# A change to a kernel

A Trainium2 kernel in Tile for eight cores. Each change is traced through the code before it is run; then its result is given, and at the end why.

## The inputs

From the reference program:

~~~python
kernel_name = 'mk_prb_d1_jaxref_r4_a6d52a'
~~~

The reference program's inputs, by name, type and shape, before any split over the cores:

~~~text
L0_attn_x: bfloat16 [1, 4096, 256]
L0_attn_Wq: bfloat16 [256, 256]
L0_attn_bq: bfloat16 [256]
L0_attn_Wk: bfloat16 [256, 256]
L0_attn_bk: bfloat16 [256]
L0_attn_Wv: bfloat16 [256, 256]
L0_attn_bv: bfloat16 [256]
L0_attn_Wo: bfloat16 [256, 256]
L0_attn_bo: bfloat16 [256]
L0_attn_gamma: bfloat16 [256]
L0_attn_beta: bfloat16 [256]
L0_attn_W1: bfloat16 [256, 1024]
L0_attn_b1: bfloat16 [1024]
L0_attn_W2: bfloat16 [1024, 256]
L0_attn_b2: bfloat16 [256]
L0_ffn_gate_w: bfloat16 [8, 256]
L0_ffn_gate_b: bfloat16 [8]
L0_ffn_up_w: bfloat16 [8, 816, 256]
L0_ffn_up_b: bfloat16 [8, 816]
L0_ffn_gp_w: bfloat16 [8, 816, 256]
L0_ffn_gp_b: bfloat16 [8, 816]
L0_ffn_down_w: bfloat16 [8, 256, 816]
L0_ffn_down_b: bfloat16 [8, 256]
~~~

## The kernel

This version passes the check below.

~~~python
from concourse.replica_groups import get_cc_xor_peer_info
import concourse.bass as bass
from concourse import mybir
from concourse.dve_ops import TENSOR_MUL_SAT, TENSOR_TENSOR_REDUCE_ADD_MIN
FP = mybir.dt.float32
BF = mybir.dt.bfloat16
I32 = mybir.dt.int32
I16 = mybir.dt.int16
U32 = mybir.dt.uint32
ACT = mybir.ActivationFunctionType
ALU = mybir.AluOpType
AX = mybir.AxisListType
ENG = mybir.EngineType
NEG = -1e30
BIG = 3.0e38
def input_shard_spec():
    return {}
def kernel(tc, ins, outs):
    nc = tc.nc
    x = ins["L0_attn_x"][0]
    out = outs[0][0]
    D, T, E, F, FF = 256, 512, 8, 816, 1024
    scale = 32.0 ** -0.5
    why = "the core index is in range(8)"
    with tc.sbuf_pool(name="const", bufs=1) as cp, \
         tc.sbuf_pool(name="work", bufs=2) as wp, \
         tc.psum_pool(name="psS", bufs=2) as psS, \
         tc.psum_pool(name="psA", bufs=2) as psA, \
         tc.psum_pool(name="psM", bufs=4) as psM:
        def ps(pool=psM):
            return pool.tile([128, 512], FP, name="mm", tag="mm")
        def psb(pool=psM):
            return pool.tile([128, 1024], BF, name="mmb", tag="mm")
        ident = cp.tile([128, 128], BF, name="ident")
        nc.gpsimd.memset(ident[:], 0.0)
        nc.gpsimd.affine_select(out=ident[:], in_=ident[:], compare_op=ALU.not_equal, fill=1.0,
                                base=0, pattern=[[-1, 128]], channel_multiplier=1)
        mhalf = cp.tile([128, 8], FP, name="mhalf")
        nc.gpsimd.memset(mhalf[:], -0.5)
        pid_s = nc.sync.partition_id()
        own = cp.tile([128, 4, D], BF, name="x_own")
        halo = cp.tile([128, D], BF, name="x_halo")
        lstart = nc.s_assert_within(pid_s * T - (pid_s > 0) * 64, 0, 4032, skip_runtime_bounds_check_because=why)
        rstart = nc.s_assert_within(pid_s * T + T - (pid_s > 6) * 64, 0, 4032, skip_runtime_bounds_check_because=why)
        nc.sync.dma_start(out=own[:], in_=x[bass.ds(pid_s * T, T), :].rearrange("(t p) d -> p t d", p=128))
        nc.sync.dma_start(out=halo[0:64, :], in_=x[bass.ds(lstart, 64), :])
        nc.sync.dma_start(out=halo[64:128, :], in_=x[bass.ds(rstart, 64), :])
        W = {}
        def load_w(n):
            W[n] = cp.tile([128, 2, D], BF, name=n)
            nc.sync.dma_start(out=W[n][:], in_=ins["L0_attn_" + n][:, :].rearrange("(k p) n -> p k n", p=128))
        for n in ("Wk", "Wq", "Wv"):
            load_w(n)
        w1 = cp.tile([128, 2, FF], BF, name="w1")
        w2 = cp.tile([128, 8, D], BF, name="w2")
        two = "(a b) -> a b"
        RQ, RK, RV, RGW, NA = 0, 2, 4, 6, 22
        rowa = cp.tile([NA, 128], BF, name="rowa")
        for at, n, src in ((RGW, 16, ins["L0_ffn_gate_w"][:, :].rearrange("e (k b) -> (e k) b", b=128)),
                           (RK, 2, ins["L0_attn_bk"][:].rearrange(two, b=128)),
                           (RQ, 2, ins["L0_attn_bq"][:].rearrange(two, b=128)),
                           (RV, 2, ins["L0_attn_bv"][:].rearrange(two, b=128))):
            nc.scalar.dma_start(out=rowa[at:at + n, :], in_=src)
        gbb = cp.tile([128, 1, E], BF, name="gbb")
        nc.scalar.dma_start(out=gbb[:, 0, :], in_=ins["L0_ffn_gate_b"][None, :].broadcast_to([128, E]))
        gT, uT, dT = [], [], []
        dL = cp.tile([128, E, D], BF, name="dL")
        for e in range(E):
            g = cp.tile([128, 2, F], BF, name=f"gT{e}")
            u = cp.tile([128, 2, F], BF, name=f"uT{e}")
            d = cp.tile([128, 6, D], BF, name=f"dT{e}")
            nc.sync.dma_start_transpose(out=g[:], in_=ins["L0_ffn_gp_w"][e])
            nc.sync.dma_start_transpose(out=u[:], in_=ins["L0_ffn_up_w"][e])
            if e == 0:
                load_w("Wo")
                nc.sync.dma_start_transpose(out=dL[:].rearrange("p e d -> p (e d)").rearrange("p (o n) -> p o n", o=1),
                                            in_=ins["L0_ffn_down_w"][:, :, 688:816].rearrange("e d f -> (e d) f"))
            nc.sync.dma_start_transpose(out=d[:], in_=ins["L0_ffn_down_w"][e][:, 0:768])
            gT.append(g); uT.append(u); dT.append(d)
            if e == 1:
                nc.sync.dma_start(out=w1[:], in_=ins["L0_attn_W1"][:, :].rearrange("(k p) n -> p k n", p=128))
                nc.sync.dma_start(out=w2[:], in_=ins["L0_attn_W2"][:, :].rearrange("(k p) n -> p k n", p=128))
        wq, wk, wv, wo = W["Wq"], W["Wk"], W["Wv"], W["Wo"]
        def down_w(e, m, k):
            return dT[e][:, m, k * 128:(k + 1) * 128] if m < 6 else dL[:, e, k * 128:(k + 1) * 128]
        ones = cp.tile([128, 128], BF, name="ones")
        nc.vector.memset(ones[:], 1.0)
        zero = cp.tile([128, 128], BF, name="zero")
        nc.vector.memset(zero[:], 0.0)
        tri = cp.tile([128, 128], BF, name="tri")
        nc.vector.memset(tri[:], 1.0)
        masks = cp.tile([128, 3, 256], BF, name="masks")
        nc.vector.memset(masks[:], 0.0)
        tab = cp.tile([128, 9, 64], BF, name="tab")
        nc.vector.memset(tab[:], 0.0)
        nc.vector.memset(tab[:, 0, :], NEG)
        nc.vector.memset(tab[:, 8, :], NEG)
        pid_v = nc.gpsimd.partition_id()
        for i in range(3):
            nc.gpsimd.affine_select(out=masks[:, i, :], in_=masks[:, i, :], compare_op=ALU.is_ge, fill=NEG,
                                    base=0, pattern=[[1, 256]], channel_multiplier=-1)
            nc.gpsimd.affine_select(out=masks[:, i, :], in_=masks[:, i, :], compare_op=ALU.is_ge, fill=NEG,
                                    base=128, pattern=[[-1, 256]], channel_multiplier=1)
            if i == 0:
                nc.gpsimd.tensor_tensor(out=masks[:, 0, 0:64], in0=masks[:, 0, 0:64],
                                        in1=tab[:, bass.ds(pid_v, 1), :], op=ALU.add)
        def ln_stats(src, n, nm):
            st = wp.tile([128, n, 6], FP, name="st" + nm)
            mv = wp.tile([128, n, 2], FP, name="mv" + nm)
            for i in range(n):
                nc.vector.bn_stats(out=st[:, i, :], in_=src(i))
            for i in range(n):
                nc.vector.bn_aggr(out=mv[:, i, :], in_=st[:, i, :])
            rs = wp.tile([128, n], FP, name="rs" + nm)
            nc.gpsimd.tensor_scalar(rs[:], mv[:, :, 1], 1e-5, None, ALU.add)
            nc.gpsimd.tensor_tensor(out=rs[:], in0=rs[:], in1=mhalf[:, 0:n], op=ALU.pow)
            return mv, rs
        with tc.high_priority():
            mv, rs = ln_stats(lambda i: own[:, i, :] if i < 4 else halo[:], 5, "1")
        xn = cp.tile([128, 5, D], BF, name="xn")
        for i in (4, 0, 1, 2, 3):
            src = own[:, i, :] if i < 4 else halo[:]
            nc.vector.tensor_scalar(xn[:, i, :], src, mv[:, i, 0:1], rs[:, i:i + 1], ALU.subtract, ALU.mult)
        nc.gpsimd.tensor_tensor(out=masks[:, 2, 192:256], in0=masks[:, 2, 192:256],
                                in1=tab[:, bass.ds(pid_v + 1, 1), :], op=ALU.add)
        nc.gpsimd.affine_select(out=tri[:], in_=tri[:], compare_op=ALU.is_ge, fill=0.0,
                                base=0, pattern=[[1, 128]], channel_multiplier=-1)
        iota8 = cp.tile([128, 1, E], FP, name="iota8")
        nc.gpsimd.iota(iota8[:], pattern=[[0, 1], [1, E]], base=0, channel_multiplier=0, allow_small_or_imprecise_dtypes=True)
        iotap = cp.tile([128, 1], FP, name="iotap")
        nc.gpsimd.iota(iotap[:], pattern=[[0, 1]], base=0, channel_multiplier=1, allow_small_or_imprecise_dtypes=True)
        iota = cp.tile([128, 1024], I16, name="iota")
        nc.gpsimd.iota(iota[:], pattern=[[1, 1024]], base=0, channel_multiplier=0)
        xT = cp.tile([128, 2, 512], BF, name="xT")
        for k in range(2):
            p = psb(psA)
            for t in range(4):
                nc.tensor.transpose(p[:, t * 128:(t + 1) * 128], own[:, t, k * 128:(k + 1) * 128], ident[:])
            nc.scalar.copy(xT[:, k, :], p[:, 0:512])
        cola = cp.tile([128, NA], FP, name="cola")
        colab = cp.tile([128, NA], BF, name="colab")
        p = psb(psA)
        nc.tensor.transpose(p[:, 0:NA], rowa[:], ident[0:NA, 0:NA])
        nc.vector.tensor_copy(cola[:], p[:, 0:NA])
        nc.vector.tensor_copy(colab[:], p[:, 0:NA])
        qb = cp.tile([128, 2], FP, name="qb")
        nc.vector.tensor_scalar(qb[:], cola[:, RQ:RQ + 2], scale, None, ALU.mult)
        gwT = colab[:, RGW:RGW + 16].rearrange("p (e k) -> p k e", k=2)
        pgate = ps(psA)
        for t in range(4):
            for k in range(2):
                nc.tensor.matmul(pgate[:, t * E:(t + 1) * E], xT[:, k, t * 128:(t + 1) * 128], gwT[:, k, :],
                                 start=k == 0, stop=k == 1)
        for k in range(2):
            nc.tensor.matmul(pgate[:, 32:40], ones[:], gwT[:, k, :], start=k == 0, stop=k == 1)
        xnT = cp.tile([128, 2, 640], BF, name="xnT")
        for k in range(2):
            p = psb()
            for t in range(4):
                nc.tensor.transpose(p[:, t * 128:(t + 1) * 128], xn[:, t, k * 128:(k + 1) * 128], ident[:])
            nc.tensor.transpose(p[:, 512:640], xn[:, 4, k * 128:(k + 1) * 128], ident[:])
            if k == 0:
                nc.vector.tensor_copy(xnT[:, k, 64:576], p[:, 0:512])
                nc.vector.tensor_copy(xnT[:, k, 0:64], p[:, 512:576])
                nc.vector.tensor_copy(xnT[:, k, 576:640], p[:, 576:640])
            else:
                nc.scalar.copy(xnT[:, k, 64:576], p[:, 0:512])
                nc.scalar.copy(xnT[:, k, 0:64], p[:, 512:576])
                nc.scalar.copy(xnT[:, k, 576:640], p[:, 576:640])
        qT = cp.tile([128, 2, 512], BF, name="qT")
        kT = cp.tile([128, 2, 640], BF, name="kT")
        for m in range(2):
            p = ps()
            for k in range(2):
                nc.tensor.matmul(p[:], wk[:, k, m * 128:(m + 1) * 128], xnT[:, k, 0:512], start=k == 0, stop=k == 1)
            nc.scalar.activation(kT[:, m, 0:512], p[:], ACT.Identity, bias=cola[:, RK + m:RK + m + 1])
            p = ps()
            for k in range(2):
                nc.tensor.matmul(p[:], wq[:, k, m * 128:(m + 1) * 128], xnT[:, k, 64:576], start=k == 0, stop=k == 1)
            nc.scalar.activation(qT[:, m, :], p[:], ACT.Identity, bias=qb[:, m:m + 1], scale=scale)
        v = cp.tile([128, 5, 8, 33], BF, name="v")
        nc.vector.memset(v[:, :, :, 32:33], 1.0)
        def late_keys():
            p = ps(psA)
            for m in range(2):
                for k in range(2):
                    nc.tensor.matmul(p[:, m * 128:(m + 1) * 128], wk[:, k, m * 128:(m + 1) * 128], xnT[:, k, 512:640],
                                     start=k == 0, stop=k == 1)
            for m in range(2):
                nc.scalar.activation(kT[:, m, 512:640], p[:, m * 128:(m + 1) * 128], ACT.Identity, bias=cola[:, RK + m:RK + m + 1])
        def values(j):
            p = ps(psA)
            for k in range(2):
                nc.tensor.matmul(p[:, 0:D], xnT[:, k, j * 128:(j + 1) * 128], wv[:, k, :], start=k == 0, stop=k == 1)
            nc.scalar.copy(v[:, j, :, 0:32], p[:, 0:D].rearrange("p (h d) -> p h d", h=8))
        lg = cp.tile([128, 4, E], FP, name="lg")
        G = cp.tile([128, 1, E], FP, name="G")
        nc.vector.tensor_copy(G[:, 0, :], pgate[:, 32:40])
        nc.vector.tensor_tensor(out=lg[:], in0=G[:].broadcast_to([128, 4, E]), in1=mv[:, 0:4, 0:1].broadcast_to([128, 4, E]), op=ALU.mult)
        nc.vector.tensor_tensor(out=lg[:], in0=pgate[:, 0:32].rearrange("p (t e) -> p t e", t=4), in1=lg[:], op=ALU.subtract)
        rs3 = rs[:].rearrange("p (t o) -> p t o", o=1)[:, 0:4, :]
        nc.vector.tensor_tensor(out=lg[:], in0=lg[:], in1=rs3.broadcast_to([128, 4, E]), op=ALU.mult)
        nc.vector.tensor_tensor(out=lg[:], in0=lg[:], in1=gbb[:].broadcast_to([128, 4, E]), op=ALU.add)
        top = cp.tile([128, 4, 8], FP, name="top")
        idx = cp.tile([128, 4, 8], U32, name="idx")
        for t in range(4):
            nc.vector.max(out=top[:, t, :], in_=lg[:, t, :])
        for t in range(4):
            nc.vector.max_index(idx[:, t, :], top[:, t, :], lg[:, t, :])
        idf = cp.tile([128, 4, 2], FP, name="idf")
        nc.vector.tensor_copy(idf[:], idx[:, :, 0:2])
        M = cp.tile([128, 2, 4, E], FP, name="M")
        L = cp.tile([128, 2, 4, E], FP, name="L")
        i8 = iota8[:].broadcast_to([128, 4, E])
        for r in range(2):
            ir = idf[:, :, r:r + 1].broadcast_to([128, 4, E])
            nc.vector.tensor_tensor(out=M[:, r], in0=i8, in1=ir, op=ALU.is_equal)
            nc.vector.tensor_tensor(out=L[:, r], in0=i8, in1=ir, op=ALU.is_gt)
        sel = cp.tile([128, 2, 4, E], BF, name="sel")
        nc.vector.tensor_tensor(out=sel[:, 0], in0=M[:, 0], in1=M[:, 1], op=ALU.add)
        nc.vector.tensor_tensor(out=sel[:, 1], in0=L[:, 0], in1=L[:, 1], op=ALU.add)
        p = ps(psA)
        pos_ps = p[:, 0:32].rearrange("p (t e) -> p t e", t=4)
        nc.tensor.matmul(p[:, 0:32], tri[:], sel[:, 0].rearrange("p t e -> p (t e)"), start=True, stop=False, skip_group_check=True)
        for s in range(1, 4):
            nc.tensor.matmul(p[:, s * E:32], ones[:], sel[:, 0, 0:4 - s].rearrange("p t e -> p (t e)"),
                             start=False, stop=s == 3, skip_group_check=True)
        p2 = ps(psA)
        for r in range(2):
            for t in range(4):
                nc.tensor.matmul(p2[:, r * E:(r + 1) * E], ones[:], sel[:, r, t, :], start=t == 0, stop=t == 3)
        cnt = cp.tile([128, 2, E], I32, name="cnt")
        nc.vector.tensor_scalar(cnt[:, 0, :], p2[:, 0:E], 1.0, None, ALU.max)
        nc.vector.tensor_copy(cnt[:, 1, :], p2[:, E:2 * E])
        pos = cp.tile([128, 4, E], FP, name="pos")
        posl = cp.tile([128, 4, E], FP, name="posl")
        nc.vector.tensor_copy(pos[:], pos_ps)
        nc.vector.tensor_tensor(out=posl[:], in0=pos[:], in1=sel[:, 0], op=ALU.mult)
        nc.vector.tensor_scalar(posl[:], posl[:], -1.0, None, ALU.add)
        offb = p2[:, E:2 * E].rearrange("p (o e) -> p o e", o=1).broadcast_to([128, 4, E])
        nc.vector.tensor_tensor(out=pos[:], in0=offb, in1=pos[:], op=ALU.add)
        RG, RB, R1, RD, RGP, NB = 0, 2, 4, 12, 28, 84
        rowb = cp.tile([NB, 128], BF, name="rowb")
        ubr = cp.tile([128, F], BF, name="ubr")
        nc.vector.memset(ubr[:], 0.0)
        gpb = ins["L0_ffn_gp_b"]
        nc.gpsimd.dma_start(out=ubr[0:E, :], in_=ins["L0_ffn_up_b"][:, :])
        for at, n, src in ((RGP, 48, gpb[:, 0:768].rearrange("e (m b) -> e m b", b=128)),
                           (RGP + 48, 8, gpb[:, 688:816]),
                           (RD, 16, ins["L0_ffn_down_b"][:, :].rearrange("e (k b) -> (e k) b", b=128)),
                           (R1, 8, ins["L0_attn_b1"][:].rearrange(two, b=128)),
                           (RG, 2, ins["L0_attn_gamma"][:].rearrange(two, b=128)),
                           (RB, 2, ins["L0_attn_beta"][:].rearrange(two, b=128))):
            nc.gpsimd.dma_start(out=rowb[at:at + n, :], in_=src)
        bc = cp.tile([128, 4, D], BF, name="bc")
        for i, n in ((3, "bo"), (1, "beta"), (2, "b2"), (0, "gamma")):
            nc.gpsimd.dma_start(out=bc[:, i, :], in_=ins["L0_attn_" + n][None, :].broadcast_to([128, D]))
        yT = []
        for e in range(2):
            yT.append(cp.tile([128, 2, 512], BF, name=f"yT{e}"))
            nc.vector.memset(yT[e][:], 0.0)
        yT = [yT[e % 2] for e in range(E)]
        colb = cp.tile([128, NB], FP, name="colb")
        p = psb(psA)
        nc.tensor.transpose(p[:, 0:NB], rowb[:], ident[0:NB, 0:NB])
        nc.vector.tensor_copy(colb[:], p[:, 0:NB])
        def col(r):
            return colb[:, r:r + 1]
        def trim():
            nc.vector.memset(dL[0:80, :, :], 0.0)
        hints = "an expert gets at most one slot per token"
        offs = {}
        def extents(e):
            offs[e] = nc.values_load(cnt[0:1, 1, e:e + 1], engines=[ENG.Pool], min_val=0, max_val=1024,
                                     skip_runtime_bounds_check_because=hints)
            for eng, et in ((nc.tensor, ENG.PE), (nc.scalar, ENG.Activation), (nc.vector, ENG.DVE)):
                n = nc.values_load(cnt[0:1, 0, e:e + 1], engines=[et], min_val=1, max_val=512,
                                   skip_runtime_bounds_check_because=hints)
                eng.move_shape([eng.shape_register(e)], [[(1, n)]])
                if et == ENG.PE:
                    eng.move_shape([eng.shape_register(8 + e)], [[(0, n)]])
                if et == ENG.Activation:
                    eng.move_shape([eng.shape_register(8 + e), eng.shape_register(16 + e)], [[(1, n), (512, 4)], [(1, n), (512, 3)]])
        def pe(ap, e):
            return ap.shape_from_register(nc.tensor.shape_register(e))
        def ac(ap, e):
            return ap.shape_from_register(nc.scalar.shape_register(e))
        def dv(ap, e):
            return ap.shape_from_register(nc.vector.shape_register(e))
        xres = cp.tile([128, 4, D], FP, name="xres")
        bow = cp.tile([128, 1, D], FP, name="bow")
        bowr = cp.tile([128, D], BF, name="bowr")
        nc.vector.memset(bowr[:], 0.0)
        pair = cp.tile([128, 128], BF, name="pair")
        nc.vector.memset(pair[:], 0.0)
        nc.vector.memset(pair[0:1, :], 1.0)
        nc.vector.memset(pair[32:33, :], 1.0)
        def residuals():
            p = ps(psA)
            for k in range(2):
                nc.tensor.matmul(p[:, 0:D], colab[:, RV + k:RV + k + 1].broadcast_to([128, 128]), wo[:, k, :], start=k == 0, stop=k == 1)
            nc.vector.tensor_tensor(out=bow[0:64, 0, :], in0=p[0:64, 0:D], in1=bc[0:64, 3, :], op=ALU.add)
            nc.vector.tensor_copy(bowr[0:1, :], bow[0:1, 0, :])
            nc.vector.tensor_copy(bowr[32:33, :], bow[32:33, 0, :])
            nc.vector.tensor_tensor(out=bowr[32:33, :], in0=bow[32:33, 0, :], in1=bowr[32:33, :], op=ALU.subtract)
            nc.gpsimd.tensor_tensor(out=bc[:, 2, :], in0=bc[:, 2, :], in1=bc[:, 1, :], op=ALU.add)
            for t in range(4):
                nc.gpsimd.tensor_tensor(out=xres[:, t, :], in0=own[:, t, :], in1=bc[:, 2, :], op=ALU.add)
        z = cp.tile([128, 4, D], BF, name="z")
        P, PT, oo, last = {}, {}, {}, {}
        def scores(t, g):
            mi = 0 if t == 0 else (2 if t == 3 else 1)
            if g == 0:
                P[t] = wp.tile([128, 8, 256], BF, name="P")
            mx = wp.tile([128, 2], FP, name="mx", bufs=4)
            S = psS.tile([128, 2, 256], FP, name="S")
            r = 32 * g
            for o in range(2):
                nc.tensor.matmul(S[:, o, :], qT[r:r + 32, o, t * 128:(t + 1) * 128],
                                 kT[r:r + 32, o, t * 128:t * 128 + 256], start=True, stop=True)
            for o in range(2):
                low = wp.tile([128, 256], FP, name="low", bufs=4)
                nc.vector.custom_op(TENSOR_TENSOR_REDUCE_ADD_MIN, out=low[:], in0=S[:, o, :], in1=masks[:, mi, :],
                                    s0=BIG, s1=-1.0, accum_out=mx[:, o:o + 1])
                last["exp"] = nc.scalar.activation(P[t][:, o * 4 + g, :], low[:], ACT.Exp, bias=mx[:, o:o + 1], scale=-1.0).ins
        def flip(t):
            PT[t] = wp.tile([128, 2, 8, 128], BF, name="PT")
            for kt in range(2):
                p = psb(psA)
                for h in range(8):
                    nc.tensor.transpose(p[:, h * 128:(h + 1) * 128], P[t][:, h, kt * 128:(kt + 1) * 128], ident[:])
                (nc.vector.tensor_copy if kt == 0 else nc.scalar.copy)(PT[t][:, kt, :, :], p[:].rearrange("p (h q) -> p h q", h=8))
        def pv(t):
            O = ps(psA)
            for h in range(8):
                for kt in range(2):
                    nc.tensor.matmul(O[:, h * 33:(h + 1) * 33], PT[t][:, kt, h, :], v[:, t + kt, h, :],
                                     start=kt == 0, stop=kt == 1)
            Ov = O[:, 0:264].rearrange("p (h d) -> p h d", h=8)
            rc = wp.tile([128, 8, 1], FP, name="rc")
            nc.vector.reciprocal(rc[:], Ov[:, :, 32:33])
            oo[t] = wp.tile([128, 8, 32], BF, name="o")
            nc.vector.tensor_tensor(out=oo[t][:], in0=Ov[:, :, 0:32], in1=rc[:].broadcast_to([128, 8, 32]), op=ALU.mult)
        oT = {}
        def turn(t):
            oT[t] = wp.tile([128, 2, 128], BF, name="oT")
            p = psb(psA)
            of = oo[t][:].rearrange("p h d -> p (h d)")
            for k in range(2):
                nc.tensor.transpose(p[:, k * 128:(k + 1) * 128], of[:, k * 128:(k + 1) * 128], ident[:])
            nc.vector.tensor_copy(oT[t][:], p[:, 0:256].rearrange("p (k q) -> p k q", k=2))
        def proj(t):
            p = ps(psA)
            nc.tensor.matmul(p[:, 0:D], ident[:], xn[:, t, :], start=True, stop=False)
            nc.tensor.matmul(p[:, 0:D], pair[:], bowr[:], start=False, stop=False)
            for k in range(2):
                nc.tensor.matmul(p[:, 0:D], oT[t][:, k, :], wo[:, k, :], start=False, stop=k == 1)
            held[t] = (p,) + ln_stats(lambda i: p[:, 0:D], 1, "2")
        held = {}
        def norm(t):
            p, mv2, rs2 = held.pop(t)
            nc.vector.tensor_scalar(z[:, t, :], p[:, 0:D], mv2[:, 0, 0:1], rs2[:, 0:1], ALU.subtract, ALU.mult)
            x1 = wp.tile([128, D], FP, name="x1", bufs=1)
            nc.gpsimd.tensor_tensor(out=x1[:], in0=z[:, t, :], in1=bc[:, 0, :], op=ALU.mult)
            nc.gpsimd.tensor_tensor(out=xres[:, t, :], in0=x1[:], in1=xres[:, t, :], op=ALU.add)
        x1T = cp.tile([128, 2, 512], BF, name="x1T", tag="xT")
        hT = cp.tile([128, 8, 512], BF, name="hT")
        def ffn_in(k):
            p = psb(psA)
            for t in range(4):
                nc.tensor.transpose(p[:, t * 128:(t + 1) * 128], z[:, t, k * 128:(k + 1) * 128], ident[:])
            nc.vector.tensor_scalar(x1T[:, k, :], p[:, 0:512], col(RG + k), col(RB + k), ALU.mult, ALU.add)
        def ffn_up(m, on_act=0):
            p = psS.tile([128, 512], FP, name="S")
            for k in range(2):
                nc.tensor.matmul(p[:], w1[:, k, m * 128:(m + 1) * 128], x1T[:, k, :], start=k == 0, stop=k == 1)
            if on_act:
                nc.scalar.activation(hT[:, m, :], p[:], ACT.Identity, bias=col(R1 + m))
            else:
                nc.vector.tensor_scalar(hT[:, m, :], p[:], col(R1 + m), None, ALU.add)
        def gelu(t):
            q = slice(t * 128, t * 128 + 128)
            with tc.issue_after(last["silu"]):
                last["gelu"] = nc.scalar.activation(hT[:, :, q], hT[:, :, q], ACT.Gelu).ins
        Yp = cp.tile([128, 2, 1536], BF, name="Yp")
        xg, hh = {}, {}
        Pe = {}
        def pick(e):
            extents(e)
            Pe[e] = wp.tile([128, 4, 512], BF, name="Pe")
            for t in range(4):
                nc.vector.tensor_scalar(dv(Pe[e][:, t, :], e), dv(iota[:, 0:512], e), posl[:, t, e:e + 1], None, ALU.is_equal)
        def gather(e):
            xg[e] = wp.tile([128, 2, 512], BF, name="xg")
            for k in range(2):
                p = ps()
                for t in range(4):
                    nc.tensor.matmul(pe(p[:], e), xn[:, t, k * 128:(k + 1) * 128], pe(Pe[e][:, t, :], e), start=t == 0, stop=t == 3)
                nc.scalar.activation(ac(xg[e][:, k, :], e), ac(p[:], e), ACT.Copy)
            hh[e] = wp.tile([128, 7, 512], BF, name="hh", bufs=3)
        gs = {}
        def gate(e, m):
            c0 = m * 128 if m < 6 else 688
            pg = ps()
            for k in range(2):
                nc.tensor.matmul(pe(pg[:], e), gT[e][:, k, c0:c0 + 128], pe(xg[e][:, k, :], e), start=k == 0, stop=k == 1)
            gs[e, m] = wp.tile([128, 512], BF, name="gs", bufs=3)
            nc.scalar.activation(ac(gs[e, m][:], e), ac(pg[:], e), ACT.Identity,
                                 bias=col(RGP + (e * 6 + m if m < 6 else 48 + e)))
        def glu(e, m):
            c0 = m * 128 if m < 6 else 688
            if m == 0:
                gate(e, 0)
            if m < 6:
                gate(e, m + 1)
            pu = ps()
            nc.tensor.matmul(pe(pu[:], e), ubr[:, c0:c0 + 128],
                             ident[:, e:e + 1].broadcast_to([128, 512]).shape_from_register(nc.tensor.shape_register(8 + e)),
                             start=True, stop=False)
            for k in range(2):
                nc.tensor.matmul(pe(pu[:], e), uT[e][:, k, c0:c0 + 128], pe(xg[e][:, k, :], e), start=False, stop=k == 1)
            nc.vector.custom_op(TENSOR_MUL_SAT, out=dv(hh[e][:, m, :], e), in0=dv(pu[:], e), in1=dv(gs[e, m][:], e), s0=BIG, s1=-BIG)
        def silu(e, b=2):
            for h in range(2):
                if b in (h, 2):
                    q = hh[e][:, 0:4, :] if h == 0 else hh[e][:, 4:7, :]
                    with tc.issue_after(last["gelu"] if "gelu" in last else last["exp"]):
                        last["silu"] = nc.scalar.activation(ac(q, 8 * (h + 1) + e), ac(q, 8 * (h + 1) + e), ACT.Silu).ins
        def down(e):
            for k in range(2):
                p = ps()
                for m in range(7):
                    nc.tensor.matmul(pe(p[:], e), down_w(e, m, k), pe(hh[e][:, m, :], e), start=m == 0, stop=m == 6)
                if k == 0 or e == 7:
                    nc.vector.tensor_scalar(dv(yT[e][:, k, :], e), dv(p[:], e), col(RD + 2 * e + k), None, ALU.add)
                else:
                    nc.scalar.activation(ac(yT[e][:, k, :], e), ac(p[:], e), ACT.Identity, bias=col(RD + 2 * e + k))
            nc.gpsimd.tensor_copy(Yp[:, :, bass.ds(offs[e], 512)], yT[e][:])
        meta = cp.tile([128, 2, 4, 3], BF, name="meta")
        gp = cp.tile([128, 2, 4], FP, name="gp")
        ms = cp.tile([128, 8, 4], FP, name="ms")
        C = []
        ex = cp.tile([128, 4, E], FP, name="ex")
        def soft():
            nc.vector.tensor_tensor(out=ex[:], in0=top[:], in1=top[:, :, 0:1].broadcast_to([128, 4, E]), op=ALU.subtract)
            nc.scalar.activation(ex[:], ex[:], ACT.Exp)
        def weights():
            Z = cp.tile([128, 4], FP, name="Z")
            nc.vector.tensor_reduce(out=Z[:], in_=ex[:], axis=AX.X, op=ALU.add)
            nc.vector.scalar_tensor_tensor(Z[:], Z[:], 1e-20, ex[:, :, 0], ALU.mult, ALU.add)
            nc.vector.tensor_tensor(out=Z[:], in0=Z[:], in1=ex[:, :, 1], op=ALU.add)
            nc.vector.reciprocal(Z[:], Z[:])
            for t in range(4):
                nc.vector.memset(meta[:, :, t, 0:1], 128.0 * t)
            for r in range(2):
                nc.vector.tensor_copy(meta[:, r, :, 1], iotap[:].broadcast_to([128, 4]))
                nc.vector.tensor_tensor(out=meta[:, r, :, 2], in0=ex[:, :, r], in1=Z[:], op=ALU.mult)
            for r in range(2):
                nc.vector.tensor_tensor(out=M[:, r], in0=M[:, r], in1=pos[:], op=ALU.mult)
                nc.vector.tensor_reduce(out=gp[:, r], in_=M[:, r], axis=AX.X, op=ALU.add)
            nc.vector.tensor_scalar(gp[:], gp[:], -1.0, None, ALU.add)
        pm = {}
        P2 = {}
        def mark(i):
            P2[i] = wp.tile([128, 1024], BF, name="P2", bufs=1)
            nc.vector.tensor_scalar(P2[i][:], iota[:], gp[:, i // 4, i % 4:i % 4 + 1], None, ALU.is_equal)
        def slots(i):
            if i == 0:
                pm[0] = ps(psA)
                nc.tensor.matmul(pm[0][:, 0:32], zero[:], ident[:, 0:32], start=True, stop=False, skip_group_check=True)
            for c in range(8):
                nc.tensor.matmul(pm[0][:, c * 4:c * 4 + 3], P2[i][:, c * 128:(c + 1) * 128], meta[:, i // 4, i % 4, :],
                                 start=False, stop=i == 7, skip_group_check=True)
            if i == 7:
                nc.vector.tensor_copy(ms[:, :, 0:3], pm[0][:, 0:32].rearrange("p (c f) -> p c f", c=8)[:, :, 0:3])
                nc.vector.tensor_tensor(out=ms[:, :, 3], in0=ms[:, :, 0], in1=ms[:, :, 1], op=ALU.add)
        def spread(c):
            if c % 4 == 0:
                C.append(wp.tile([128, 4, 512], BF, name="C", tag="P"))
            nc.vector.tensor_scalar(C[c // 4][:, c % 4, :], iota[:, 0:512], ms[:, c, 3:4], ms[:, c, 2:3], ALU.is_equal, ALU.mult)
        yn = []
        po = {}
        fin = cp.tile([128, 4, D], BF, name="fin", tag="kT")
        def rows(h):
            yn.append(cp.tile([128, 4, D], BF, name=f"yn{h}", tag=("qT", "z")[h]))
            p = psb()
            for c in range(4):
                for k in range(2):
                    nc.tensor.transpose(p[:, (c * 2 + k) * 128:(c * 2 + k + 1) * 128],
                                        Yp[:, k, (h * 4 + c) * 128:(h * 4 + c + 1) * 128], ident[:])
            nc.vector.tensor_copy(yn[h][:], p[:].rearrange("p (c d) -> p c d", c=4))
        def third(t, pairs):
            first, n = t not in po, len(pairs)
            if first:
                po[t], parts[t] = ps(psA), 0
            parts[t] += 1
            for k, (a, b) in enumerate(pairs):
                nc.tensor.matmul(po[t][:, 0:D], a, b, start=first and k == 0, stop=parts[t] == 3 and k == n - 1)
            if parts[t] == 3:
                nc.vector.tensor_tensor(out=fin[:, t, :], in0=po[t][:, 0:D], in1=xres[:, t, :], op=ALU.add)
        parts = {}
        def combine(t, h):
            third(t, [(C[h][:, c, t * 128:(t + 1) * 128], yn[h][:, c, :]) for c in range(4)])
        def ffn_down(t):
            third(t, [(hT[:, k, t * 128:(t + 1) * 128], w2[:, k, :]) for k in range(8)])
        steps = {"S": scores, "T": flip, "V": pv, "O": turn, "W": proj, "Z": norm, "R": residuals, "X": soft, "Y": weights,
                 "q": values, "K": late_keys, "i": ffn_in, "f": ffn_up, "d": ffn_down, "p": pick, "G": gather, "m": glu,
                 "s": silu, "D": down, "k": mark, "l": slots, "c": spread, "N": trim, "A": rows, "B": combine, "e": gelu}
        def run(a, b=""):
            a, b = a.split(), b.split()
            i = j = 0
            while i < len(a) or j < len(b):
                if j >= len(b) or (i < len(a) and i * len(b) <= j * len(a)):
                    w = a[i]
                    i += 1
                else:
                    w = b[j]
                    j += 1
                steps[w[0]](*[int(c) for c in w[1:]])
        with tc.manual_schedule(engines={ENG.PE, ENG.DVE}):
            run("S00 S01 q0 S02 q1 S03 p0 R X")
            run("S10 T0 S11 V0 q2 S12 O0 S13 W0 q3 S20 Z0",
                "G0 p1 m00 m01 m02 m03 G1 m04 m05 m06")
            run("T1 S21 V1 K S22 O1 S23 W1 q4 S30 Z1", "N p2 m10 m11 m12 m13 m14 G2 m15 m16")
            run("T2 S31 V2 S32 O2 S33 W2", "m20 m21 m22 m23")
            run("s0 s1 T3 Z2 p3 V3 D0 O3 D1 Y W3 Z3", "m24 m25 m26 s2 G3 m30 m31")
            run("D2 k0 l0 k1 l1 k2", "m32 m33 p4 m34 s30 G4 m35 m36 m40 m41")
            run("s31 m42 l2 k3 D3 m43 l3 k4 p5 m44 s40 l4 k5 G5 m45 m46 l5 k6")
            run("m50 s41 m51 l6 k7 m52 D4 p6 l7 i0 m53 i1 s50 G6 m54 f0 m55 f11 m56 f2")
            run("m60 s51 m61 f31 m62 D5 p7 m63 f4 G7 m64 f51 m65 f6 m66", "c0 c1")
            run("m70 s6 f71 m71 m72 D6 m73 m74 m75 m76 s7", "c2 c3 c4 c5")
            run("e0 e1 e2 e3 A0 B00 B10 D7 c6 c7 A1 d0 B01 d1 B11 B20 B21 d2 B30 B31 d3")
        every = [wp.tile([128, 8, D], BF, name=f"every{t}", tag="PT") for t in range(2)] + \
                [wp.tile([128, 8, D], BF, name=f"every{t}", tag="hh", bufs=3) for t in (2, 3)]
        ov = out[:, :].rearrange("(r t p) d -> t p r d", t=4, p=128)
        with tc.collective(replica_groups=[list(range(8))], shared_outs=[a[:] for a in every], sems=4) as cc:
            for arm in tc.SwitchCoreId([ENG.Pool, ENG.SP], n=128):
                node, me = arm.node_id_4, arm.logical
                rank, home = me % 8, me - me % 8
                if rank:
                    to = get_cc_xor_peer_info(me, rank, node_id_4=node)
                    for t in range(4):
                        cc.remote_dma(every[t][:, rank, :], fin[:, t, :], remote_sem=cc.sems[t], pid=to.peer_pid,
                                      routing_id=to.peer_routing_id, dma_engine_mask=to.peer_dma_mask)
                else:
                    cc.wait_entry_barrier(synchronizes=[])
                    total = sum(get_cc_xor_peer_info(home + r, r, node_id_4=node).peer_dma_mask.bit_count() for r in range(1, 8))
                    for t in range(4):
                        nc.gpsimd.tensor_copy(every[t][:, 0, :], fin[:, t, :])
                        cc.wait_inc(cc.sems[t], total, acquire=[every[t][:]])
                        nc.sync.dma_start(out=ov[t], in_=every[t][:])
~~~

## The check

Each version is built for the chip and then run in the instruction-level simulator with its race detector on. The run must end, and the outputs must be finite and agree with the reference within bounds. A version can fail by a data race, a semaphore race, a deadlock, NaN or inf, wrong values, a read of memory that it has not written, or a refusal by the build. The simulator fills memory that was never written with NaN and refuses most reads of bytes that still belong to an earlier tile. Tile gives a tile its slot at its first write; tiles of one tag take their slots in the order in which the code first writes them, while other ready work may be reordered; a deadlock over slots is found when the kernel is built.

## Change 1, to the kernel above

~~~diff
--- before.py
+++ after.py
@@ -13,6 +13,7 @@
 ENG = mybir.EngineType
 NEG = -1e30
 BIG = 3.0e38
+DIRECT = 6
 def input_shard_spec():
     return {}
 def kernel(tc, ins, outs):
@@ -271,8 +272,9 @@
         hints = "an expert gets at most one slot per token"
         offs = {}
         def extents(e):
-            offs[e] = nc.values_load(cnt[0:1, 1, e:e + 1], engines=[ENG.Pool], min_val=0, max_val=1024,
-                                     skip_runtime_bounds_check_because=hints)
+            for et in (ENG.Activation, ENG.DVE) if e >= DIRECT else (ENG.Pool,):
+                offs[e, et] = nc.values_load(cnt[0:1, 1, e:e + 1], engines=[et], min_val=0, max_val=1024,
+                                             skip_runtime_bounds_check_because=hints)
             for eng, et in ((nc.tensor, ENG.PE), (nc.scalar, ENG.Activation), (nc.vector, ENG.DVE)):
                 n = nc.values_load(cnt[0:1, 0, e:e + 1], engines=[et], min_val=1, max_val=512,
                                    skip_runtime_bounds_check_because=hints)
@@ -431,11 +433,17 @@
                 p = ps()
                 for m in range(7):
                     nc.tensor.matmul(pe(p[:], e), down_w(e, m, k), pe(hh[e][:, m, :], e), start=m == 0, stop=m == 6)
-                if k == 0 or e == 7:
+                if e >= DIRECT:
+                    if k == 0:
+                        nc.vector.tensor_scalar(Yp[:, k, bass.ds(offs[e, ENG.DVE], 512)], p[:], col(RD + 2 * e + k), None, ALU.add)
+                    else:
+                        nc.scalar.activation(Yp[:, k, bass.ds(offs[e, ENG.Activation], 512)], p[:], ACT.Identity, bias=col(RD + 2 * e + k))
+                elif k == 0:
                     nc.vector.tensor_scalar(dv(yT[e][:, k, :], e), dv(p[:], e), col(RD + 2 * e + k), None, ALU.add)
                 else:
                     nc.scalar.activation(ac(yT[e][:, k, :], e), ac(p[:], e), ACT.Identity, bias=col(RD + 2 * e + k))
-            nc.gpsimd.tensor_copy(Yp[:, :, bass.ds(offs[e], 512)], yT[e][:])
+            if e < DIRECT:
+                nc.gpsimd.tensor_copy(Yp[:, :, bass.ds(offs[e, ENG.Pool], 512)], yT[e][:])
         meta = cp.tile([128, 2, 4, 3], BF, name="meta")
         gp = cp.tile([128, 2, 4], FP, name="gp")
         ms = cp.tile([128, 8, 4], FP, name="ms")
@@ -529,7 +537,7 @@
             run("m50 s41 m51 l6 k7 m52 D4 p6 l7 i0 m53 i1 s50 G6 m54 f0 m55 f11 m56 f2")
             run("m60 s51 m61 f31 m62 D5 p7 m63 f4 G7 m64 f51 m65 f6 m66", "c0 c1")
             run("m70 s6 f71 m71 m72 D6 m73 m74 m75 m76 s7", "c2 c3 c4 c5")
-            run("e0 e1 e2 e3 A0 B00 B10 D7 c6 c7 A1 d0 B01 d1 B11 B20 B21 d2 B30 B31 d3")
+            run("D7 e0 e1 e2 e3 A0 c6 c7 B00 B10 A1 d0 B01 d1 B11 B20 B21 d2 B30 B31 d3")
         every = [wp.tile([128, 8, D], BF, name=f"every{t}", tag="PT") for t in range(2)] + \
                 [wp.tile([128, 8, D], BF, name=f"every{t}", tag="hh", bufs=3) for t in (2, 3)]
         ov = out[:, :].rearrange("(r t p) d -> t p r d", t=4, p=128)
~~~

### Trace

1. Hunks in order.
 a. `DIRECT = 6`: a new constant.
 b. `extents(e)`: `offs` is keyed `(e, engine)`. Experts 6 and 7 load `cnt[0:1, 1, e]` on Activation and DVE, and the others load it on Pool.
 c. `down(e)`: experts 6 and 7 write `Yp[:, k, off:off+512]` straight from the PSUM tile `p` (pool `psM`, tag `mm`, 4 banks), DVE for k=0 and Activation for k=1. The operands are `p[:]` and a 512-column slice, with no `dv`/`ac` wrapper.
 d. The Pool copy out of `yT` stays for e < 6 only. The `e == 7` arm on DVE is gone.
 e. Last `run`: `D7` moves ahead of `e0..e3` and `A0`, and `c6 c7` move ahead of `B00 B10`.

2. Names in `extents`. For e=0 the tuple is `(ENG.Pool,)` and the key is `(0, Pool)`. The reader is `offs[e, ENG.Pool]` under `if e < DIRECT`, so e=0..5 match. For e=6 the keys `(6, Activation)` and `(6, DVE)` are made in `p6`, which runs before `D6`. For e=7 they are made in `p7`, before `D7`. Each reader uses the register of its own engine: `nc.vector` with `ENG.DVE`, `nc.scalar` with `ENG.Activation`. The source `cnt` is written by `nc.vector.tensor_copy(cnt[:, 1, :], ...)` well before any pick. Nothing is unnamed or unwritten here.

3. Bounds of the new destination. The offset is declared in 0..1024 and the length is 512, so the last column is at most 1535. `Yp` is `[128, 2, 1536]`, which holds it. The output is bf16 in SBUF at a whole-element offset, and the input is fp32 in PSUM. The Trainium skill's PSUM page lets VectorE and ScalarE read PSUM. `col(...)` is a `[P,1]` fp32 scalar in SBUF. All operands are legal for their engines.

4. Is writing 512 columns instead of n harmful to `Yp`? Take round numbers, n=128 for every expert. Expert 6 starts at 768 and writes 768..1279, of which 768..895 is meant. Expert 7 starts at 896 and writes 896..1407, so it covers the tail of expert 6 up to 1024. `rows` reads `(h*4+c)*128` up to column 1023. Whatever expert 7 leaves past 1023 is never read. The values would therefore come out right if the tail data could be read at all, provided the writes land in expert order. For k=0 the order is Pool's e=5 and then DVE 6 and 7; for k=1 it is Pool's e=5 and then Activation 6 and 7. These are writes to one tile in code order, and the cross-engine pair is a tracked write-after-write.

5. What does the source tail hold? The writer is
 `nc.tensor.matmul(pe(p[:], e), down_w(e, m, k), pe(hh[e][:, m, :], e), start=m == 0, stop=m == 6)`
 and `pe` is `ap.shape_from_register(nc.tensor.shape_register(e))`. That register was set by `eng.move_shape([eng.shape_register(e)], [[(1, n)]])`, with n loaded from `cnt[0:1, 0, e]`. All seven matmuls of the group write columns 0..n-1 only. The first has `start`, which on the Trainium skill's PSUM page clears the written bits of the bank and leaves the data of unwritten bytes in place. With n near 128, columns 128..511 (bytes 512..2047 of the bank) are not written by this tile.

6. Could n be 512, so that no tail exists? `cnt[:, 0, :]` is `max(count, 1)`. The counts over eight experts add up to 512 tokens times 2 picks, which is 1024. For no tail, both expert 6 and expert 7 would have to be picked by all 512 tokens, leaving none for the other six. With routing from drawn inputs that does not happen, so the tail exists for at least one of them and in practice for both.

7. Are those tail bytes then never written, or another tile's? `psM`, tag `mm`, has four slots of one bank each. The first tiles are the two `psb()` of `xnT`, k=0 and k=1, writing bf16 columns 0..639, which is 1280 bytes each. The next four are `ps()` for kT and qT at m=0 and m=1, each writing all 512 fp32 columns. These four fill four successive slots, so every bank is full of finite data of earlier tiles. Later `gather`, `gate`, `glu` and `down` tiles write only n columns. When `D6` takes its bank, the bytes past its n still belong to an earlier tile.

8. Does any line of `down` cover the tail first? There is no memset on `p` and no full-width matmul into it. The old route read `dv(p[:], e)` and `ac(p[:], e)`, which stop at n, and wrote into `yT[e]`, which is zeroed by `nc.vector.memset(yT[e][:], 0.0)`. Only that zeroed tile was read at full width, by Pool. The new `p[:]` in `nc.vector.tensor_scalar(Yp[:, k, ...], p[:], ...)` has no register shape, so all 512 columns are read. The Activation form for k=1 does the same. The check's simulator refuses most reads of bytes that still belong to an earlier tile. This is followed to the failure: the first refusal comes at `D6`, k=0 or k=1, before any `rows`.

9. Could it surface as NaN first? The stale bytes are finite from step 7, so they bring no NaN. Wrong values are also not the form, since step 4 shows that the tail is overwritten or unread.

10. PSUM banks between the engines. k=0 and k=1 use separate `ps()` tiles, hence separate banks, and DVE and Activation read different ones. The reads follow the group's last matmul by data dependence. No collision is added.

11. The reorder in the last `run`. `D7` needs `s7`, the last item of the run before, and `p7`. `A0` reads `Yp` columns 0..511 and now comes after `D7`, with the dependence in code order. `c6 c7` write the C tile begun at `c4` and need only `ms`, complete after `l7`. `C` takes its slots of tag `P` at `c0` and `c4`, as before, and `yn` takes `qT` and then `z` in the same order. `gelu` still follows `last["silu"]`. No slot cycle appears.

12. Weighing. Names, offsets, bank use, write order and slot order hold. The one fault is the full-width PSUM read in step 8, where only n columns belong to the current tile. It is met on every schedule at `D6` and does not depend on timing. The remaining doubt is whether the simulator's ownership check treats the bank as wholly taken over by the new tile; the stated check speaks of bytes. The forecast is a refused read of another tile's data.

Verdict before the run: it reads memory that it has not written, or goes out of bounds (chance of passing: 10 in 100).

### Result

The version read memory that it had not written, or went out of bounds.

~~~text
concourse.bass_interp.WorkerFailure: Worker process crashed during simulation: 1 (exit code 1), 2 (exit code 1), 3 (exit code 1), 4 (exit code 1), 5 (exit code 1), 6 (exit code 1), 7 (exit code 1), 8 (exit code 1)
Worker 1 raised RuntimeError: Attempt to read data for psum tensor mm_2102 (id: 201) accessed memory that's potentially conflicting with
- mm_315 (line 32, id: 9)
- mm_1164 (line 32, id: 97)
- mm_1872 (line 32, 
~~~

## Trying a fix

Step 8 found this: `mm_2102` is read past n, over bytes left by `mm_315`, `mm_1164`, `mm_1872`; the message is cut there. Both direct reads need 512 written columns. One zero matmul opening each group supplies them, and leaves the offset destination unchanged.

~~~diff
--- before.py
+++ after.py
@@ -432,6 +432,9 @@
             for k in range(2):
                 p = ps()
+                if e >= DIRECT:
+                    nc.tensor.matmul(p[:], zero[:], ident[:, 0:1].broadcast_to([128, 512]), start=True, stop=False, skip_group_check=True)
                 for m in range(7):
-                    nc.tensor.matmul(pe(p[:], e), down_w(e, m, k), pe(hh[e][:, m, :], e), start=m == 0, stop=m == 6)
+                    nc.tensor.matmul(pe(p[:], e), down_w(e, m, k), pe(hh[e][:, m, :], e),
+                                     start=m == 0 and e < DIRECT, stop=m == 6, skip_group_check=e >= DIRECT)
                 if e >= DIRECT:
                     if k == 0:
~~~

The zero matmul writes all 512 columns and sets their written bits, so the seven narrower matmuls add onto zero and the full-width reads find only this tile's data. Expert order still overwrites each tail below column 1024. It needs no new tile or slot. The risks are the group check with mixed widths, though `pos_ps` already mixes them, and a hidden fault in the register-offset writes to `Yp`. Passing is likely. Chance of passing: 85 in 100.

The patched version passed the check.

The run confirms that a full-width zero matmul ahead of each group clears the refusal, and that the register-offset writes, the mixed widths and the moved `D7` pass the check; the patched version was not run on a chip. The patch cures the fault, because every column that either engine reads is now written by the tile itself. It costs four more TensorE matmuls, two per expert. The whole change is kept.

## Why change 1 failed

The rule is the one printed under "The check": most reads, these two among them, may take in only bytes that their own tile has written, so here a tile whose matmuls stop at n may be read to n and no further. Before the change, `dv(p[:], e)` and `ac(p[:], e)` stopped both reads there, and the full-width copy took `yT[e]` in SBUF instead.

By the code, only the checker objects. Expert 6's surplus columns lie inside expert 7's 512-column write, and expert 7's lie past column 1023, which `rows` never reads. The zero matmul therefore meets the check's rule and changes no value in the columns that `rows` reads.

The trace in hindsight. The forecast was right, by the true cause. Step 5 decided it, showing matmuls of n columns, and step 8 set the unbounded `p[:]` against them.

One phrase of step 8 is loose, "Only that zeroed tile was read at full width". `yT` is two tiles shared by the experts and zeroed once; in the kernel before the change, the tile used at `D6` also holds columns of experts 0, 2 and 4. What protects that copy is that the tile is its own and written.

"the first refusal comes at `D6`" is a guess, as is "in practice for both" in step 6; the message names no expert. Recounted and sound: 512..2047, 768..1279, 896..1407. The result settles the doubt in step 12: ownership goes by bytes, not by bank. The patched version keeps the moved `D7` and both direct writes into `Yp`, so steps 3 and 11 stand.

To carry over. When a change drops a register-shaped bound from a read of a PSUM tile whose matmuls are bounded by that register, compare the columns read with the columns written by this tile, since the rest of the bank still counts as earlier tiles' data.
